# A change to a kernel

A Trainium2 kernel in Tile for eight cores. Each change is traced through the code before it is run; then its result is given, and at the end why.

## The inputs

From the reference program:

~~~python
kernel_name = 'mk_adj_resnorm_d2_adj_r2_7d6f2f'
~~~

The reference program's inputs, by name, type and shape, before any split over the cores:

~~~text
x: bfloat16 [2048, 512]
adj: bfloat16 [2048, 2048]
L0_gnn_W_seq: bfloat16 [512, 512]
L0_gnn_a1: bfloat16 [32]
L0_gnn_a2: bfloat16 [32]
L0_gnn_W_out: bfloat16 [512, 512]
L0_gnn_b_out: bfloat16 [512]
L1_gnn_W: bfloat16 [8, 512, 64]
L1_gnn_a1: bfloat16 [8, 64]
L1_gnn_a2: bfloat16 [8, 64]
L1_gnn_W1: bfloat16 [256, 512]
L1_gnn_b1: bfloat16 [256]
L1_gnn_W2: bfloat16 [128, 256]
L1_gnn_b2: bfloat16 [128]
L1_gnn_W3: bfloat16 [256, 128]
L1_gnn_b3: bfloat16 [256]
L1_gnn_W4: bfloat16 [512, 256]
L1_gnn_b4: bfloat16 [512]
~~~

## The kernel

This version passes the check below.

~~~python
import contextlib
import concourse.bass as bass
import concourse.tile as tile
from concourse import mybir
from concourse.masks import make_identity
from concourse.kernels.custom_comms.mesh import tile_mesh_alltoall_device
from concourse.kernels.custom_comms.subchip_allgather import get_dma_mask_from_physical
from concourse.libnrt import PhysicalAddress
from concourse.replica_groups import logical_to_physical_core_id
BF = mybir.dt.bfloat16
F32 = mybir.dt.float32
A = mybir.AluOpType
AF = mybir.ActivationFunctionType
COMPUTE = {
    mybir.EngineType.PE, mybir.EngineType.DVE, mybir.EngineType.Activation, mybir.EngineType.Pool,
}
GROUPS = [list(range(8))]
N = 2048
D = 512
NT = N // 128
CLAMP = 40.0
EPS = 1e-5
PLAN0 = (
    "D0 xS0 D5 xS1 D7 D9 P0 xS2 M5 xS3 D3 A1 E5 M7 M9 E7 A2 P3 E0 M1 E9 A8 D4 E1 M2 A6 "
    "M4 E2 P8 E3 D10 E4 D12 A16 M6 M12 A15 E6 P10 E8 M16 E12 A18 D17 E16 D13 M17 A11 M18 P15 E17 E10 "
    "A20 M13 E18 M11 E13 A25 D14 E11 D23 P20 E15 M14 A26 M23 E14 A21 M25 E23 D19 P26 E25 A24 D27 E20 M19 A30 "
    "M27 E19 M24 E27 P21 E26 A22 M30 E24 D31 xT0 xT1 A29 xT2 xV xT3 E30 M22 P31 D28 xC0 E21 xC1 M29 xC2 E22 "
    "xC3 M28 E29 xF E28 xG E31 "
)
PLAN1 = (
    "A3 D6 D0 M6 A1 P3 M0 E6 D2 A4 E0 M1 D9 E1 A11 M4 P2 E3 M9 A7 E4 D15 E9 D13 A5 M15 "
    "P11 E2 M7 E15 A8 M5 E7 D10 A14 E5 M8 P13 E11 M10 E8 M14 E10 D12 E14 M12 E13 E12 "
)
def input_shard_spec():
    return {"x": (("core_a", "core_b", "hbm"), None)}
def kernel(tc, ins, outs):
    nc = tc.nc
    out = outs[0]
    with (
        tc.sbuf_pool(name="const", bufs=1) as cp,
        tc.sbuf_pool(name="work", bufs=1) as wp,
        tc.sbuf_pool(name="ring", bufs=4) as rp,
        tc.psum_pool(name="acc", bufs=1) as ap_,
        tc.psum_pool(name="ps", bufs=4) as pp,
    ):
        ident = cp.tile([128, 128], BF, name="ident")
        x_sb = cp.tile([128, 2, D], BF, name="x_sb")
        w0 = cp.tile([128, 4, D], BF, name="w0")
        wo = cp.tile([128, 4, D], BF, name="wo")
        w1g = cp.tile([128, 4, 8, 64], BF, name="w1g")
        m1t = cp.tile([128, 4, 256], BF, name="m1t")
        m2t = cp.tile([128, 2, 128], BF, name="m2t")
        m3t = cp.tile([128, 1, 256], BF, name="m3t")
        m4t = cp.tile([128, 2, 512], BF, name="m4t")
        adjT = cp.tile([128, NT, N], BF, name="adjT")
        av1 = cp.tile([128, 2, 4], BF, name="av1")
        bo = cp.tile([1, D], BF, name="bo")
        b4 = cp.tile([1, D], BF, name="b4")
        b123 = cp.tile([128, 5], BF, name="b123")
        bias = cp.tile([128, 5], F32, name="bias")
        ones = cp.tile([1, 128], BF, name="ones")
        col1 = cp.tile([128, 1], BF, name="col1")
        wz = cp.tile([128, 512], BF, name="wz")
        nc.vector.memset(wz[:], 0.0)
        make_identity(nc, ident[:])
        nc.vector.memset(ones[:], 1.0)
        nc.vector.memset(col1[:], 1.0)
        def warm(n, after=None):
            src = wz[:] if after is None else after
            t = pp.tile([128, 512], F32, name="warm", tag="warm", bufs=1)
            for _ in range(n):
                nc.tensor.matmul(t[:], lhsT=wz[:, 0:128], rhs=src, start=True, stop=True, skip_group_check=True)
        warm(12)
        arow = cp.tile([1, 2, 32], BF, name="arow")
        for i, nm in enumerate(("L0_gnn_a1", "L0_gnn_a2")):
            nc.scalar.dma_start(arow[:, i, :], ins[nm][:].unsqueeze(0))
        nc.scalar.preload_act_table_set("natural_log_exp_and_others")
        def adj_load(j0, j1):
            nc.sync.dma_start_transpose(adjT[:, j0:j1, :], ins["adj"][:, j0 * 128 : j1 * 128])
        def late_loads():
            for kt in range(4):
                nc.sync.dma_start(
                    w1g[:, kt], ins["L1_gnn_W"][:, kt * 128 : kt * 128 + 128, :].rearrange("h p d -> p h d")
                )
            with nc.allow_non_contiguous_dma(reason="small vectors"):
                for i, nm in enumerate(("L1_gnn_a1", "L1_gnn_a2")):
                    nc.sync.dma_start(av1[:, i], ins[nm][:, :].flatten().rearrange("(q p) -> p q", p=128))
                nc.sync.dma_start(b123[:, 0:2], ins["L1_gnn_b1"][:].rearrange("(m p) -> p m", p=128))
                nc.sync.dma_start(b123[:, 2:3], ins["L1_gnn_b2"][:].unsqueeze(1))
                nc.sync.dma_start(b123[:, 3:5], ins["L1_gnn_b3"][:].rearrange("(m p) -> p m", p=128))
            nc.sync.dma_start(wo[:], ins["L0_gnn_W_out"][:, :].rearrange("(k p) f -> p k f", p=128))
            nc.sync.dma_start(bo[:], ins["L0_gnn_b_out"][:].unsqueeze(0))
            nc.sync.dma_start(b4[:], ins["L1_gnn_b4"][:].unsqueeze(0))
        ab0 = cp.tile([128, 4, 32], BF, name="ab0")
        ab1 = cp.tile([128, 4, 16], BF, name="ab1")
        sel = cp.tile([128, 2, 128], BF, name="sel")
        epsc = cp.tile([128, 1], F32, name="epsc")
        nc.vector.memset(sel[:], 0.0)
        for i in range(2):
            for g in range(4):
                o = (g // 2) * 4 + 2 * i + g % 2
                nc.vector.memset(sel[32 * g : 32 * g + 32, i, o : o + 121 : 40], 1.0)
        nc.vector.memset(ab1[:], 0.0)
        nc.vector.memset(epsc[:], EPS)
        f1 = ab1[:].rearrange("p a b -> p (a b)")
        def early_vectors(arow):
            arep = cp.tile([1, 2, 4, 32], BF, name="arep")
            nc.vector.tensor_copy(arep[:], arow[:].unsqueeze(2).to_broadcast([1, 2, 4, 32]))
            ac = pp.tile([128, 2], F32, name="ac", tag="ps")
            for i in range(2):
                nc.tensor.matmul(
                    ac[:, i : i + 1], lhsT=arep[:, i].rearrange("p a b -> p (a b)"), rhs=ones[:, 0:1],
                    start=True, stop=True,
                )
            acs = cp.tile([128, 2], F32, name="acs")
            nc.vector.tensor_copy(acs[:], ac[:])
            t0 = cp.tile([128, 128], BF, name="abt")
            nc.vector.tensor_scalar(t0[:], sel[:, 0, :], acs[:, 0:1], None, A.mult)
            nc.vector.scalar_tensor_tensor(
                ab0[:].rearrange("p a b -> p (a b)"), sel[:, 1, :], acs[:, 1:2], t0[:], A.mult, A.add
            )
        def late_vectors():
            nc.vector.tensor_copy(bias[:], b123[:])
            for i in range(2):
                for g in range(2):
                    o = 2 * g + i
                    nc.vector.tensor_copy(f1[64 * g : 64 * g + 64, o : o + 61 : 20], av1[64 * g : 64 * g + 64, i, :])
        def transpose_weight(w, name):
            wT = wp.tile([128, 4, D], BF, name=name + "T", tag="wT")
            for q in range(4):
                t = pp.tile([128, 4, 128], BF, name="tp", tag="ps")
                for kt in range(4):
                    nc.tensor.transpose(t[:, kt, :], w[:, kt, q * 128 : q * 128 + 128], ident[:])
                cpy = nc.vector.tensor_copy if q % 2 == 0 else nc.scalar.copy
                cpy(wT[:, q, :], t[:].rearrange("p a b -> p (a b)"))
            return wT
        def fold_sums(wT, ab, ncol):
            ps = pp.tile([128, 4, ncol], F32, name="fold", tag="ps")
            for kt in range(4):
                for q in range(4):
                    nc.tensor.matmul(
                        ps[:, kt, :], lhsT=wT[:, q, kt * 128 : kt * 128 + 128], rhs=ab[:, q, :],
                        start=(q == 0), stop=(q == 3),
                    )
            return ps
        def fold_copy(ps, ncol, name):
            wa = cp.tile([128, 4, ncol], BF, name=name + "A")
            nc.vector.tensor_copy(wa[:], ps[:])
            return wa
        def fold(wT, ab, ncol, name):
            return fold_copy(fold_sums(wT, ab, ncol), ncol, name)
        def transpose_rows(src, name, evac=None):
            dst = wp.tile([128, 4, 2, 128], BF, name=name, tag="tr", bufs=2)
            for rb in range(2):
                t = pp.tile([128, 4, 128], BF, name="tp", tag="ps")
                for k in range(4):
                    nc.tensor.transpose(t[:, k, :], src(rb, k), ident[:])
                if evac is not None:
                    evac(dst[:, :, rb, :], t[:])
                elif rb == 0:
                    nc.vector.tensor_copy(dst[:, :, rb, :], t[:])
                else:
                    nc.scalar.copy(dst[:, :, rb, :], t[:])
            return dst
        def project(xT, w, get_wa, nh, name):
            width = 32 + 2 * nh
            snd = wp.tile([128, 8, 2, width], F32, name=name + "snd", tag="snd")
            rcv = cp.tile([128, 8, 2, width], F32, name=name + "rcv")
            sb = snd[:].rearrange("p s b w -> p (s b w)").bitcast(BF).rearrange("p (s b w) -> p s b w", s=8, b=2)
            wa = None
            for rb in range(2):
                ps = pp.tile([128, D], F32, name="proj", tag="ps")
                for k in range(4):
                    nc.tensor.matmul(ps[:], lhsT=xT[:, k, rb, :], rhs=w[:, k, :], start=(k == 0), stop=(k == 3))
                v = ps[:].rearrange("p (s c) -> p s c", s=8)
                if rb == 0:
                    nc.vector.tensor_copy(sb[:, :, rb, 0:64], v)
                    wa = get_wa()
                else:
                    nc.scalar.copy(sb[:, :, rb, 0:64], v)
            ss = pp.tile([128, 2, 8, 2 * nh], F32, name="score", tag="ps")
            for rb in range(2):
                for k in range(4):
                    nc.tensor.matmul(ss[:, rb], lhsT=xT[:, k, rb, :], rhs=wa[:, k, :], start=(k == 0), stop=(k == 3))
            nc.vector.tensor_copy(snd[:, :, :, 32:].rearrange("p s b w -> p b s w"), ss[:])
            tile_mesh_alltoall_device(
                tc,
                rcv[:].rearrange("p r b w -> p r (b w)"),
                snd[:].rearrange("p r b w -> p r (b w)"),
                replica_groups=GROUPS,
            )
            return rcv, sb
        def out_of_range(s2, nh, name):
            mx = wp.tile([128, 2], F32, name=name + "mx")
            bad = wp.tile([128, 1], BF, name=name + "bad")
            cnt = wp.tile([1, 1], mybir.dt.int32, name=name + "cnt")
            s2v = s2.rearrange("p j h -> p h j")
            nc.vector.tensor_reduce(mx[:, 0:1], s2v, mybir.AxisListType.XY, A.max)
            nc.vector.tensor_reduce(mx[:, 1:2], s2v, mybir.AxisListType.XY, A.min)
            nc.vector.tensor_scalar(mx[:, 1:2], mx[:, 1:2], -1.0, mx[:, 0:1], A.mult, A.max)
            nc.vector.tensor_scalar(bad[:], mx[:, 0:1], mx[:, 1:2], CLAMP, A.max, A.is_gt)
            t = pp.tile([1, 1], F32, name="cnt", tag="ps")
            nc.tensor.matmul(t[:], lhsT=bad[:], rhs=col1[:], start=True, stop=True)
            nc.vector.tensor_copy(cnt[:], t[:])
            return nc.values_load(cnt[:], min_val=0, max_val=128)
        def attend_true_max(rcv, nh, dh, layer, hid, name):
            r32 = rcv[:].rearrange("p r b w -> p (r b) w")
            rbf = rcv[:].rearrange("p r b w -> p (r b w)").bitcast(BF).rearrange("p (j w) -> p j w", j=NT)
            s1 = r32[:, :, 32 : 32 + nh]
            s2 = r32[:, :, 32 + nh : 32 + 2 * nh]
            big = 65500.0 if layer == 0 else 9e15
            at = (lambda h: bass.ds(h, 1)) if nh > 1 else (lambda h: slice(0, 1))
            parts = [wp.tile([128, NT], BF, name=name + "sp%d" % i) for i in range(3)]
            rest = wp.tile([128, NT], F32, name=name + "rest")
            s1h = wp.tile([128, NT], F32, name=name + "s1h")
            seq = wp.tile([128, NT, dh], BF, name=name + "seq")
            with tc.For_i(0, nh, 1) if nh > 1 else contextlib.nullcontext(0) as h:
                nc.vector.tensor_copy(rest[:].unsqueeze(2), s2[:, :, at(h)])
                nc.vector.tensor_copy(s1h[:].unsqueeze(2), s1[:, :, at(h)])
                nc.vector.tensor_copy(
                    seq[:], rbf[:, :, bass.ds(h * dh, dh)] if nh > 1 else rbf[:, :, 0:dh]
                )
                for i in range(3):
                    nc.vector.tensor_copy(parts[i][:], rest[:])
                    if i < 2:
                        nc.vector.tensor_tensor(rest[:], rest[:], parts[i][:], A.subtract)
                S2 = [rp.tile([128, 1024], F32, name="S2" + name, tag="ep", bufs=3) for _ in range(2)]
                for c in range(4):
                    ub = pp.tile([128, 512], F32, name="ub", tag="ps")
                    for j in range(4):
                        for i in range(3):
                            nc.tensor.matmul(
                                ub[:, j * 128 : j * 128 + 128],
                                lhsT=parts[i][:, 4 * c + j : 4 * c + j + 1].to_broadcast([128, 128]),
                                rhs=ident[:], start=(i == 0), stop=(i == 2),
                            )
                    nc.vector.tensor_copy(S2[c // 2][:, c % 2 * 512 : c % 2 * 512 + 512], ub[:])
                with tc.For_i(0, NT, 1) as it:
                    an = rp.tile([128, N], BF, name="t" + name, tag="e", bufs=8)
                    nc.sync.dma_start(an[:], ins["adj"][bass.ds(it * 128, 128), :])
                    m = wp.tile([128, 7], F32, name="fm", tag="fm")
                    nc.vector.tensor_copy(m[:, 6:7], s1h[:, bass.ds(it, 1)])
                    es = []
                    for c in range(2):
                        e = rp.tile([128, 1024], F32, name="t" + name, tag="e", bufs=8)
                        f = rp.tile([128, 1024], F32, name="t" + name, tag="e", bufs=8)
                        ac = an[:, c * 1024 : c * 1024 + 1024]
                        nc.vector.tensor_scalar(f[:], S2[c][:], m[:, 6:7], None, A.add)
                        nc.vector.scalar_tensor_tensor(e[:], f[:], 0.2, f[:], A.mult, A.max)
                        if layer:
                            nc.vector.tensor_scalar(f[:], ac, 0.0, None, A.is_gt)
                            nc.vector.tensor_scalar(f[:], f[:], big, -big, A.mult, A.add)
                        else:
                            nc.vector.tensor_scalar(f[:], ac, big, -big, A.mult, A.add)
                        nc.vector.tensor_tensor(e[:], e[:], f[:], A.add)
                        nc.vector.tensor_reduce(m[:, c : c + 1], e[:], mybir.AxisListType.X, A.max)
                        es.append(e)
                    nc.vector.tensor_scalar(m[:, 0:1], m[:, 0:1], m[:, 1:2], -1.0, A.max, A.mult)
                    p = rp.tile([128, N], BF, name="e" + name, tag="e", bufs=8)
                    for c in range(2):
                        nc.scalar.activation(
                            p[:, c * 1024 : c * 1024 + 1024], es[c][:], AF.Exp, bias=m[:, 0:1], accum_out=m[:, 2 + c : 3 + c]
                        )
                    nc.vector.tensor_tensor(m[:, 4:5], m[:, 2:3], m[:, 3:4], A.add)
                    nc.vector.reciprocal(m[:, 5:6], m[:, 4:5])
                    pT = rp.tile([128, NT, 128], BF, name="e" + name, tag="ep", bufs=3)
                    for q in range(4):
                        t = pp.tile([128, 4, 128], BF, name="tp", tag="ps")
                        for k in range(4):
                            jt = 4 * q + k
                            nc.tensor.transpose(t[:, k, :], p[:, jt * 128 : jt * 128 + 128], ident[:])
                        nc.vector.tensor_copy(pT[:, 4 * q : 4 * q + 4, :], t[:])
                    o = pp.tile([128, dh], F32, name="fo", tag="ps")
                    for jt in range(NT):
                        nc.tensor.matmul(
                            o[:], lhsT=pT[:, jt, :], rhs=seq[:, jt, :], start=(jt == 0), stop=(jt == NT - 1)
                        )
                    nc.vector.tensor_scalar(hid[:, bass.ds(it, 1), at(h), :], o[:].unsqueeze(1).unsqueeze(1), m[:, 5:6], None, A.mult)
        def attend(rcv, nh, dh, plan, hid, hr, name, nwarm, hooks=None):
            r32 = rcv[:].rearrange("p r b w -> p (r b) w")
            rbf = rcv[:].rearrange("p r b w -> p (r b w)").bitcast(BF).rearrange("p (j w) -> p j w", j=NT)
            s1 = r32[:, :, 32 : 32 + nh]
            s2 = r32[:, :, 32 + nh : 32 + 2 * nh]
            s12c = wp.tile([128, NT, 2 * nh], F32, name=name + "s12c")
            ucol = wp.tile([128, NT, nh], BF, name=name + "ucol")
            wcol = wp.tile([128, NT, nh], F32, name=name + "wcol")
            nwcol = wp.tile([128, NT, nh], F32, name=name + "nwcol")
            es2 = wp.tile([128, NT, nh], F32, name=name + "es2")
            el2 = wp.tile([128, NT, nh], F32, name=name + "el2")
            V = wp.tile([128, NT, nh, dh + 1], BF, name=name + "V", tag="V")
            L = wp.tile([128, NT, nh, dh + 1], BF, name=name + "L", tag="L")
            U = [wp.tile([128, N], BF, name=name + "U%d" % h, tag="U%d" % h) for h in range(nh)]
            s12 = r32[:, :, 32 : 32 + 2 * nh]
            nc.vector.tensor_scalar(s12c[:], s12, CLAMP, -CLAMP, A.min, A.max)
            s1c, s2c = s12c[:, :, 0:nh], s12c[:, :, nh : 2 * nh]
            nc.scalar.activation(ucol[:], s1c, AF.Exp, scale=0.8)
            nc.scalar.activation(wcol[:], s2c, AF.Exp, scale=-0.8)
            nc.vector.tensor_scalar(nwcol[:], wcol[:], -1.0, None, A.mult)
            nc.scalar.activation(es2[:], s2c, AF.Exp)
            nc.scalar.activation(el2[:], s2c, AF.Exp, scale=0.2)
            thirds = ((0, 8, nc.vector.tensor_copy), (8, 12, nc.scalar.copy), (12, 16, nc.vector.tensor_copy))
            halves = ((0, 8, nc.vector.tensor_copy), (8, 16, nc.scalar.copy))
            for h in range(nh):
                for j0, j1, cpy in halves if h else thirds:
                    ub = pp.tile([128, (j1 - j0) * 128], BF, name="ub", tag="ps")
                    for j in range(j0, j1):
                        nc.tensor.transpose(
                            ub[:, (j - j0) * 128 : (j - j0) * 128 + 128],
                            ucol[:, j, h : h + 1].to_broadcast([128, 128]), ident[:],
                        )
                    cpy(U[h][:, j0 * 128 : j1 * 128], ub[:])
            for dst, f in ((V, es2), (L, el2)):
                nc.gpsimd.tensor_tensor(
                    dst[:, :, :, 0:dh], rbf[:, :, 0:64].rearrange("p j (h d) -> p j h d", h=nh),
                    f[:].unsqueeze(3).to_broadcast([128, NT, nh, dh]), A.mult,
                )
                nc.gpsimd.tensor_copy(dst[:, :, :, dh : dh + 1], f[:].unsqueeze(3))
            far = out_of_range(s2, nh, name)
            acc = ap_.tile([128, 3, 512], F32, name="acc", tag="acc")
            cell = nh * (dh + 1)
            started = set()
            def accumulate(lhs, rhs, h, last):
                for ib in range(NT):
                    b, c = divmod(ib, 7)
                    o = c * cell + h * (dh + 1)
                    nc.tensor.matmul(
                        acc[:, b, o : o + dh + 1], lhsT=lhs[:, ib * 128 : ib * 128 + 128], rhs=rhs,
                        start=b not in started, stop=last, skip_group_check=True,
                    )
                    started.add(b)
            tokens = plan.split()
            units = {}
            pool_last = [int(t[1:]) for t in tokens if t[0] == "P"][-1]
            with tc.manual_schedule(engines=COMPUTE):
                for pos, token in enumerate(tokens):
                    if token[0] == "x":
                        hooks[token]()
                        continue
                    op, k = token[0], int(token[1:])
                    jt, h = divmod(k, nh)
                    if op in "AD":
                        tag, bufs = ("ep", 3) if "P%d" % k in tokens else ("e", 8)
                        e = units[k] = rp.tile([128, N], BF, name=tag + name, tag=tag, bufs=bufs)
                        if op == "A":
                            nc.scalar.activation(e[:], U[h][:], AF.Relu, bias=nwcol[:, jt, h : h + 1])
                        else:
                            nc.vector.tensor_scalar(e[:], U[h][:], wcol[:, jt, h : h + 1], None, A.max)
                    elif op in "MP":
                        eng = nc.gpsimd if op == "P" else nc.vector
                        eng.tensor_tensor(units[k][:], units[k][:], adjT[:, jt, :], A.mult)
                        if k == pool_last:
                            nc.gpsimd.memset(hr[:, 0, 0, 0:1], 0.0)
                    else:
                        if "A%d" % k in tokens:
                            accumulate(adjT[:, jt, :], L[:, jt, h, :], h, False)
                        accumulate(units[k], V[:, jt, h, :], h, pos == len(tokens) - 1)
            warm(nwarm, units[int(tokens[-1][1:])][:, 0:512])
            for b in range(3):
                n = min(7, NT - 7 * b)
                v = acc[:, b, 0 : n * cell].rearrange("p (i h d) -> p i h d", i=n, h=nh)
                rec = wp.tile([128, 7, nh, 1], F32, name=name + "rec%d" % b)
                nc.vector.reciprocal(rec[:, :n], v[:, :, :, dh : dh + 1])
                nc.vector.tensor_tensor(
                    hid[:, 7 * b : 7 * b + n], v[:, :, :, 0:dh], rec[:, :n].to_broadcast([128, n, nh, dh]), A.mult
                )
            with tc.If(far > 0, preferred_fallthrough_block=False):
                attend_true_max(rcv, nh, dh, 0 if nh == 2 else 1, hid, name)
        def to_rows(hid, hr, name, evac=None):
            tile_mesh_alltoall_device(
                tc, hr[:], hid[:].rearrange("p (s b) h d -> p s b (h d)", b=2), "R P S b c -> S P b R c",
                replica_groups=GROUPS,
            )
            return transpose_rows(
                lambda rb, k: hr[:, rb, 2 * k : 2 * k + 2, :].rearrange("p a b -> p (a b)"), name + "hT", evac
            )
        def moments(r):
            st = wp.tile([128, 6], F32, name="bnst", tag="bnst", bufs=2)
            mv = wp.tile([128, 2], F32, name="bnmv", tag="bnmv", bufs=2)
            nc.vector.bn_stats(st[:], r)
            nc.vector.bn_aggr(mv[:], st[:])
            return mv
        def inv_std(mv):
            ln = wp.tile([128, 1], F32, name="bnln", tag="bnln", bufs=2)
            rs = wp.tile([128, 1], F32, name="bnrs", tag="bnrs", bufs=2)
            nc.scalar.activation(ln[:], mv[:, 1:2], AF.Ln, bias=epsc[:])
            nc.scalar.activation(rs[:], ln[:], AF.Exp, scale=-0.5)
            return rs
        def layernorm(r, dst):
            mv = moments(r)
            rs = inv_std(mv)
            nc.vector.tensor_scalar(dst, r, mv[:, 0:1], rs[:], A.subtract, A.mult)
        with tc.manual_schedule(engines={mybir.EngineType.SP}):
            nc.sync.dma_start(w0[:], ins["L0_gnn_W_seq"][:, :].rearrange("(k p) f -> p k f", p=128))
            nc.sync.dma_start(x_sb[:], ins["x"][:, :].rearrange("(b p) f -> p b f", p=128))
            adj_load(0, 1)
            adj_load(1, 2)
            w0T = transpose_weight(w0[:], "w0")
            xT = transpose_rows(lambda rb, k: x_sb[:, rb, k * 128 : k * 128 + 128], "xT")
            early_vectors(arow)
            rcv0, snd0 = project(xT, w0[:], lambda: fold(w0T, ab0, 32, "w0"), 2, "l0")
            stage = adjT[:, NT - 2 : NT, :].rearrange("p j (i c) -> p (j i c)", c=256).rearrange("p (i c) -> p i c", c=256)
            nc.sync.dma_start(stage, ins["adj"][:, 256:512].rearrange("(i p) c -> p i c", p=128))
            for j in range(4, 12, 2):
                adj_load(j, j + 2)
            nc.sync.dma_start_transpose(m1t[:], ins["L1_gnn_W1"][:, :])
            nc.sync.dma_start_transpose(m2t[:], ins["L1_gnn_W2"][:, :])
            nc.sync.dma_start_transpose(m3t[:], ins["L1_gnn_W3"][:, :])
            nc.sync.dma_start_transpose(m4t[:], ins["L1_gnn_W4"][:, :])
            adj_load(12, 14)
        warm(4, snd0[:, :, 0, 0:64])
        w1v = w1g[:].rearrange("p k h d -> p k (h d)")
        wa1 = []
        def stage_transpose(q):
            jt, c = divmod(q, 2)
            t = late_ps["s%d" % q] = pp.tile([128, 1024], BF, name="tp", tag="ps")
            for i in range(8):
                nc.tensor.transpose(
                    t[:, i * 128 : i * 128 + 128], stage[:, 8 * c + i, jt * 128 : jt * 128 + 128], ident[:]
                )
        def stage_copy(q):
            jt, c = divmod(q, 2)
            if q == 0:
                stage_transpose(0)
                stage_transpose(1)
            elif q == 2:
                stage_transpose(2)
                stage_transpose(3)
            nc.scalar.copy(adjT[:, 2 + jt, c * 1024 : c * 1024 + 1024], late_ps["s%d" % q][:])
            if q == 3:
                with tc.manual_schedule(engines={mybir.EngineType.SP}):
                    adj_load(NT - 2, NT)
                    late_loads()
        w1T = wp.tile([128, 4, D], BF, name="w1T", tag="wT")
        late_ps = {}
        def late_transpose(q):
            t = late_ps[q] = pp.tile([128, 4, 128], BF, name="tp", tag="ps")
            for kt in range(4):
                nc.tensor.transpose(t[:, kt, :], w1v[:, kt, q * 128 : q * 128 + 128], ident[:])
        def late_copy(q):
            nc.scalar.copy(w1T[:, q, :], late_ps[q][:].rearrange("p a b -> p (a b)"))
        def late_fold():
            late_ps["f"] = fold_sums(w1T, ab1, 16)
        def late_fold_copy():
            wa1.append(fold_copy(late_ps["f"], 16, "w1"))
        hooks0 = {"xV": late_vectors, "xF": late_fold, "xG": late_fold_copy}
        for q in range(4):
            hooks0["xS%d" % q] = lambda q=q: stage_copy(q)
            hooks0["xT%d" % q] = lambda q=q: late_transpose(q)
            hooks0["xC%d" % q] = lambda q=q: late_copy(q)
        hr = [cp.tile([128, 2, 8, 64], BF, name="hr%d" % i) for i in range(2)]
        hb0 = wp.tile([128, NT, 2, 32], BF, name="hb0")
        attend(rcv0, 2, 32, PLAN0, hb0, hr[0], "l0", 14, hooks0)
        x1 = wp.tile([128, 2, D], F32, name="x1")
        x1b = wp.tile([128, 2, D], BF, name="x1b")
        with tc.manual_schedule(engines={mybir.EngineType.PE, mybir.EngineType.DVE, mybir.EngineType.Activation}):
            hT = to_rows(hb0, hr[0], "l0")
            ys = []
            for rb in range(2):
                y = pp.tile([128, D], F32, name="y", tag="ps")
                nc.tensor.matmul(y[:], lhsT=ones[:], rhs=bo[:], start=True, stop=False)
                for k in range(4):
                    nc.tensor.matmul(y[:], lhsT=hT[:, k, rb, :], rhs=wo[:, k, :], start=False, stop=(k == 3))
                ys.append(y)
            warm(14, hT[:, :, 1, :])
            exs = [wp.tile([128, D], F32, name="ex%d" % rb) for rb in range(2)]
            zs = [wp.tile([128, D], F32, name="z%d" % rb) for rb in range(2)]
            for rb in range(2):
                nc.scalar.activation(exs[rb][:], ys[rb][:], AF.Exp)
            def residual(rb):
                nc.vector.scalar_tensor_tensor(zs[rb][:], exs[rb][:], 1.0, x_sb[:, rb, :], A.min, A.add)
                nc.vector.scalar_tensor_tensor(zs[rb][:], ys[rb][:], 0.0, zs[rb][:], A.max, A.add)
            residual(0)
            m0 = moments(zs[0][:])
            residual(1)
            r0 = inv_std(m0)
            shift = wp.tile([128, 1], F32, name="shift")
            nc.vector.tensor_scalar(shift[:], m0[:, 0:1], r0[:], -1.0, A.mult, A.mult)
            nc.scalar.activation(x1b[:, 0, :], zs[0][:], AF.Identity, bias=shift[:], scale=r0[:])
            m1 = moments(zs[1][:])
            r1 = inv_std(m1)
            x1T = wp.tile([128, 4, 2, 128], BF, name="x1T", tag="tr", bufs=2)
            def turn(rb):
                t = pp.tile([128, 4, 128], BF, name="tp", tag="ps")
                for k in range(4):
                    nc.tensor.transpose(t[:, k, :], x1b[:, rb, k * 128 : k * 128 + 128], ident[:])
                nc.vector.tensor_copy(x1T[:, :, rb, :], t[:])
            nc.vector.tensor_scalar(x1b[:, 1, :], zs[1][:], m1[:, 0:1], r1[:], A.subtract, A.mult)
            turn(0)
            turn(1)
            rcv1, snd1 = project(x1T, w1v, lambda: wa1[0], 1, "l1")
        for rb, (m, r) in enumerate(((m0, r0), (m1, r1))):
            nc.gpsimd.tensor_scalar(x1[:, rb, :], zs[rb][:], m[:, 0:1], r[:], A.subtract, A.mult)
        warm(10, snd1[:, :, 0, 0:64])
        hid1 = wp.tile([128, NT, 1, 64], BF, name="hid1")
        attend(rcv1, 1, 64, PLAN1, hid1, hr[1], "l1", 10)
        def elu_evac(dst, src):
            e = wp.tile([128, 512], F32, name="eh", tag="eh", bufs=2)
            e = e[:].rearrange("p (a b) -> p a b", a=4)
            nc.scalar.activation(e, src, AF.Exp)
            nc.vector.tensor_scalar(e, e, -1.0, 0.0, A.add, A.min)
            nc.vector.tensor_tensor(dst, src, e, A.max)
        def fill(n):
            t = pp.tile([128, 512], F32, name="warm", tag="warm", bufs=1)
            for _ in range(n):
                nc.tensor.matmul(t[:, 0:128], lhsT=wz[:, 0:128], rhs=wz[:, 0:128], start=True, stop=True, skip_group_check=True)
        o1 = wp.tile([128, 2, 2, 128], BF, name="o1")
        o2 = wp.tile([128, 1, 2, 128], BF, name="o2")
        o3 = wp.tile([128, 2, 2, 128], BF, name="o3")
        x1lo = wp.tile([128, 2, D], BF, name="x1lo")
        yo = wp.tile([128, 2, D], BF, name="yo")
        with tc.manual_schedule(engines={mybir.EngineType.PE, mybir.EngineType.DVE, mybir.EngineType.Activation}):
            ym = [pp.tile([128, D], F32, name="y2", tag="ps") for _ in range(2)]
            for rb in range(2):
                nc.vector.tensor_tensor(x1lo[:, rb, :], x1[:, rb, :], x1b[:, rb, :], A.subtract)
                nc.tensor.matmul(ym[rb][:], lhsT=ones[:], rhs=b4[:], start=True, stop=False)
                nc.tensor.matmul(ym[rb][:], lhsT=ident[:], rhs=x1b[:, rb, :], start=False, stop=False)
            for rb in range(2):
                nc.tensor.matmul(ym[rb][:], lhsT=ident[:], rhs=x1lo[:, rb, :], start=False, stop=False)
            eT = to_rows(hid1, hr[1], "l1", elu_evac)
            mlp = ap_.tile([128, 3, 512], F32, name="mlp", tag="acc")
            def dense(nk, nm, wT, src, rb, bank, at):
                for m in range(nm):
                    for k in range(nk):
                        nc.tensor.matmul(
                            mlp[:, bank, at + 128 * m : at + 128 * m + 128], lhsT=wT[:, k, m * 128 : m * 128 + 128],
                            rhs=src[:, k, rb, :], start=(k == 0), stop=(k == nk - 1), skip_group_check=True,
                        )
            def relu(dst, rb, m, bank, at, bcol, on_act):
                ps = mlp[:, bank, at + 128 * m : at + 128 * m + 128]
                bcol += m
                if on_act:
                    nc.scalar.activation(dst[:, m, rb, :], ps, AF.Relu, bias=bias[:, bcol : bcol + 1])
                else:
                    nc.vector.tensor_scalar(dst[:, m, rb, :], ps, bias[:, bcol : bcol + 1], 0.0, A.add, A.max)
            def close(rb):
                for k in range(2):
                    nc.tensor.matmul(ym[rb][:], lhsT=o3[:, k, rb, :], rhs=m4t[:, k, :], start=False, stop=(k == 1))
            def apply(rb, mv, rs):
                for c in range(2):
                    v = slice(c * 256, c * 256 + 256)
                    nc.vector.tensor_scalar(yo[:, rb, v], ym[rb][:, v], mv[:, 0:1], rs[:], A.subtract, A.mult)
            fill(20)
            dense(4, 2, m1t, eT, 0, 0, 0)
            relu(o1, 0, 0, 0, 0, 0, True)
            relu(o1, 0, 1, 0, 0, 0, False)
            fill(6)
            dense(2, 1, m2t, o1, 0, 0, 256)
            relu(o2, 0, 0, 0, 256, 2, False)
            dense(4, 2, m1t, eT, 1, 1, 0)
            relu(o1, 1, 0, 1, 0, 0, True)
            dense(1, 2, m3t, o2, 0, 2, 0)
            relu(o3, 0, 0, 2, 0, 3, True)
            relu(o3, 0, 1, 2, 0, 3, False)
            relu(o1, 1, 1, 1, 0, 0, False)
            fill(6)
            close(0)
            dense(2, 1, m2t, o1, 1, 1, 256)
            relu(o2, 1, 0, 1, 256, 2, True)
            mv0 = moments(ym[0][:])
            dense(1, 2, m3t, o2, 1, 2, 256)
            relu(o3, 1, 0, 2, 256, 3, True)
            rs0 = inv_std(mv0)
            relu(o3, 1, 1, 2, 256, 3, False)
            close(1)
            apply(0, mv0, rs0)
            mv1 = moments(ym[1][:])
            rs1 = inv_std(mv1)
            apply(1, mv1, rs1)
        H = D // 2
        every = adjT[:, 0:4, :].rearrange("p j (r c f) -> p (j r c) f", r=2, c=4).rearrange("p (c r) f -> p c r f", c=4)
        yv = yo[:].rearrange("p b (c f) -> p (b c) f", c=2)
        with tc.collective(replica_groups=GROUPS, sems=4, shared_outs=[every]) as cc:
            for arm in tc.SwitchCoreId([mybir.EngineType.Pool], n=256):
                rank = arm.logical % 8
                phys = [
                    logical_to_physical_core_id(arm.logical - rank + r, arm.node_id_4 & 1, trn_type="TRN2")
                    for r in range(8)
                ]
                root = PhysicalAddress.from_phys(phys[0])
                masks = [get_dma_mask_from_physical(p, phys[0]) for p in phys]
                for c in range(4 if rank else 0):
                    cc.remote_dma(
                        every[:, c, rank], yv[:, c, :], remote_sem=cc.sems[c], pid=root.pnc, routing_id=root.rid,
                        dma_engine_mask=masks[rank],
                    )
                if rank == 0:
                    cc.wait_entry_barrier(synchronizes=[every])
                    for c in range(4):
                        cc.wait_inc(cc.sems[c], sum(m.bit_count() for m in masks[1:]), acquire=[every[:, c]])
        for rb in range(2):
            nc.sync.dma_start(out[rb * 128 : rb * 128 + 128, :], yo[:, rb, :])
        ov = out[:, :].rearrange("(r b p) (c f) -> b c p r f", b=2, p=128, c=2)
        for c in range(4):
            nc.sync.dma_start(ov[c // 2, c % 2][:, 1:8, :], every[:, c, 1:8, :])
~~~

## The check

Each version is built for the chip and then run in the instruction-level simulator with its race detector on. The run must end, and the outputs must be finite and agree with the reference within bounds. A version can fail by a data race, a semaphore race, a deadlock, NaN or inf, wrong values, a read of memory that it has not written, or a refusal by the build. The simulator fills memory that was never written with NaN and refuses most reads of bytes that still belong to an earlier tile. Tile gives a tile its slot at its first write; tiles of one tag take their slots in the order in which the code first writes them, while other ready work may be reordered; a deadlock over slots is found when the kernel is built.

## Change 1, to the kernel above

~~~diff
--- before.py
+++ after.py
@@ -21,15 +21,14 @@
 CLAMP = 40.0
 EPS = 1e-5
 PLAN0 = (
-    "D0 xS0 D5 xS1 D7 D9 P0 xS2 M5 xS3 D3 A1 E5 M7 M9 E7 A2 P3 E0 M1 E9 A8 D4 E1 M2 A6 "
-    "M4 E2 P8 E3 D10 E4 D12 A16 M6 M12 A15 E6 P10 E8 M16 E12 A18 D17 E16 D13 M17 A11 M18 P15 E17 E10 "
-    "A20 M13 E18 M11 E13 A25 D14 E11 D23 P20 E15 M14 A26 M23 E14 A21 M25 E23 D19 P26 E25 A24 D27 E20 M19 A30 "
-    "M27 E19 M24 E27 P21 E26 A22 M30 E24 D31 xT0 xT1 A29 xT2 xV xT3 E30 M22 P31 D28 xC0 E21 xC1 M29 xC2 E22 "
-    "xC3 M28 E29 xF E28 xG E31 "
+    "D0 A2 D5 D1 D8 P0 xS0 M1 xS1 D3 E1 xS2 M5 xS3 M8 E5 A6 P2 E0 M3 E8 A10 D4 E3 M6 A12 "
+    "D13 E6 P10 D9 E2 M13 A7 M12 E13 M9 A14 E12 P4 E10 M7 E9 A15 M14 E7 D16 E14 A20 D11 D17 P16 E4 "
+    "M11 A23 M20 E11 M17 A21 E20 D19 P15 E17 E16 D25 A18 M21 M19 E21 A26 M18 E19 P23 E15 M25 E18 A29 M26 E25 "
+    "D22 A24 E26 xV D28 P29 E23 M22 A27 xW M24 E22 M28 E24 xY A30 M27 E28 E29 D31 E27 M30 M31 E30 E31 "
 )
 PLAN1 = (
-    "A3 D6 D0 M6 A1 P3 M0 E6 D2 A4 E0 M1 D9 E1 A11 M4 P2 E3 M9 A7 E4 D15 E9 D13 A5 M15 "
-    "P11 E2 M7 E15 A8 M5 E7 D10 A14 E5 M8 P13 E11 M10 E8 M14 E10 D12 E14 M12 E13 E12 "
+    "A1 D2 D6 M2 A0 P1 M6 E2 D11 A8 E6 D9 M11 A3 M8 E11 P0 E1 M9 A4 E8 D7 E9 D14 A5 D10 "
+    "M4 P3 E0 A12 M14 E4 M5 E14 A13 M12 E5 P7 M10 E3 E12 M13 E10 D15 E13 M15 E7 E15 "
 )
 def input_shard_spec():
     return {"x": (("core_a", "core_b", "hbm"), None)}
@@ -276,7 +275,7 @@
                             o[:], lhsT=pT[:, jt, :], rhs=seq[:, jt, :], start=(jt == 0), stop=(jt == NT - 1)
                         )
                     nc.vector.tensor_scalar(hid[:, bass.ds(it, 1), at(h), :], o[:].unsqueeze(1).unsqueeze(1), m[:, 5:6], None, A.mult)
-        def attend(rcv, nh, dh, plan, hid, hr, name, nwarm, hooks=None):
+        def attend(rcv, nh, dh, plan, hid, hr, name, nwarm, hooks=None, closing=None):
             r32 = rcv[:].rearrange("p r b w -> p (r b) w")
             rbf = rcv[:].rearrange("p r b w -> p (r b w)").bitcast(BF).rearrange("p (j w) -> p j w", j=NT)
             s1 = r32[:, :, 32 : 32 + nh]
@@ -318,10 +317,11 @@
             far = out_of_range(s2, nh, name)
             acc = ap_.tile([128, 3, 512], F32, name="acc", tag="acc")
             cell = nh * (dh + 1)
+            per = 7 if nh == 2 else 6
             started = set()
             def accumulate(lhs, rhs, h, last):
                 for ib in range(NT):
-                    b, c = divmod(ib, 7)
+                    b, c = divmod(ib, per)
                     o = c * cell + h * (dh + 1)
                     nc.tensor.matmul(
                         acc[:, b, o : o + dh + 1], lhsT=lhs[:, ib * 128 : ib * 128 + 128], rhs=rhs,
@@ -354,15 +354,28 @@
                         if "A%d" % k in tokens:
                             accumulate(adjT[:, jt, :], L[:, jt, h, :], h, False)
                         accumulate(units[k], V[:, jt, h, :], h, pos == len(tokens) - 1)
-            warm(nwarm, units[int(tokens[-1][1:])][:, 0:512])
-            for b in range(3):
-                n = min(7, NT - 7 * b)
-                v = acc[:, b, 0 : n * cell].rearrange("p (i h d) -> p i h d", i=n, h=nh)
-                rec = wp.tile([128, 7, nh, 1], F32, name=name + "rec%d" % b)
-                nc.vector.reciprocal(rec[:, :n], v[:, :, :, dh : dh + 1])
-                nc.vector.tensor_tensor(
-                    hid[:, 7 * b : 7 * b + n], v[:, :, :, 0:dh], rec[:, :n].to_broadcast([128, n, nh, dh]), A.mult
-                )
+                if closing is not None:
+                    closing()
+                warm(nwarm, units[int(tokens[-1][1:])][:, 0:512])
+                vs, recs = [], []
+                for b in range(3):
+                    n = min(per, NT - per * b)
+                    v = acc[:, b, 0 : n * cell].rearrange("p (i h d) -> p i h d", i=n, h=nh)
+                    rec = wp.tile([128, per, nh, 1], F32, name=name + "rec%d" % b)
+                    nc.vector.reciprocal(rec[:, :n], v[:, :, :, dh : dh + 1])
+                    vs.append((v, n))
+                    recs.append(rec)
+                for b in range(2):
+                    v, n = vs[b]
+                    nc.vector.tensor_tensor(
+                        hid[:, per * b : per * b + n], v[:, :, :, 0:dh], recs[b][:, :n].to_broadcast([128, n, nh, dh]), A.mult
+                    )
+                v, n = vs[2]
+                for i in range(n):
+                    for h in range(nh):
+                        nc.scalar.activation(
+                            hid[:, 2 * per + i, h, :], v[:, i, h, 0:dh], AF.Copy, scale=recs[2][:, i, h, :]
+                        )
             with tc.If(far > 0, preferred_fallthrough_block=False):
                 attend_true_max(rcv, nh, dh, 0 if nh == 2 else 1, hid, name)
         def to_rows(hid, hr, name, evac=None):
@@ -409,7 +422,6 @@
             adj_load(12, 14)
         warm(4, snd0[:, :, 0, 0:64])
         w1v = w1g[:].rearrange("p k h d -> p k (h d)")
-        wa1 = []
         def stage_transpose(q):
             jt, c = divmod(q, 2)
             t = late_ps["s%d" % q] = pp.tile([128, 1024], BF, name="tp", tag="ps")
@@ -438,59 +450,109 @@
                 nc.tensor.transpose(t[:, kt, :], w1v[:, kt, q * 128 : q * 128 + 128], ident[:])
         def late_copy(q):
             nc.scalar.copy(w1T[:, q, :], late_ps[q][:].rearrange("p a b -> p (a b)"))
-        def late_fold():
-            late_ps["f"] = fold_sums(w1T, ab1, 16)
-        def late_fold_copy():
-            wa1.append(fold_copy(late_ps["f"], 16, "w1"))
-        hooks0 = {"xV": late_vectors, "xF": late_fold, "xG": late_fold_copy}
+        def weight_mean():
+            t = late_ps["m"] = pp.tile([128, D], F32, name="wm", tag="ps")
+            for k in range(4):
+                nc.tensor.matmul(t[:], lhsT=mean512[:], rhs=w1v[:, k, :], start=(k == 0), stop=(k == 3))
+        def weight_mean_copy():
+            nc.scalar.copy(wmean[:], late_ps["m"][:])
+        def closing0():
+            for q in range(4):
+                late_transpose(q)
+            for q in range(4):
+                late_copy(q)
+            for rb in range(2):
+                nc.scalar.activation(
+                    xc[:, rb, :], x_sb[:, rb, :], AF.Identity, bias=shift1[:], scale=-1.0 / D, accum_out=xmean[:, rb : rb + 1]
+                )
+            for rb in range(2):
+                nc.scalar.activation(xc[:, rb, :], x_sb[:, rb, :], AF.Identity, bias=xmean[:, rb : rb + 1])
+            ps = fold_sums(w1T, ab1, 16)
+            nc.scalar.copy(wa[:], ps[:])
+            nc.scalar.copy(waf[:], ps[:])
+        wa = cp.tile([128, 4, 16], BF, name="wa")
+        waf = cp.tile([128, 4, 16], F32, name="waf")
+        mean512 = cp.tile([128, 128], BF, name="mean512")
+        nc.gpsimd.memset(mean512[:], 1.0 / D)
+        shift1 = cp.tile([128, 1], F32, name="shift1")
+        nc.gpsimd.memset(shift1[:], -1.0 / D)
+        wmean = cp.tile([128, D], F32, name="wmean")
+        xmean = cp.tile([128, 2], F32, name="xmean")
+        xc = cp.tile([128, 2, D], F32, name="xc")
+        hooks0 = {"xV": late_vectors, "xW": weight_mean, "xY": weight_mean_copy}
         for q in range(4):
             hooks0["xS%d" % q] = lambda q=q: stage_copy(q)
-            hooks0["xT%d" % q] = lambda q=q: late_transpose(q)
-            hooks0["xC%d" % q] = lambda q=q: late_copy(q)
         hr = [cp.tile([128, 2, 8, 64], BF, name="hr%d" % i) for i in range(2)]
         hb0 = wp.tile([128, NT, 2, 32], BF, name="hb0")
-        attend(rcv0, 2, 32, PLAN0, hb0, hr[0], "l0", 14, hooks0)
+        attend(rcv0, 2, 32, PLAN0, hb0, hr[0], "l0", 14, hooks0, closing0)
         x1 = wp.tile([128, 2, D], F32, name="x1")
         x1b = wp.tile([128, 2, D], BF, name="x1b")
+        x1lo = wp.tile([128, 2, D], BF, name="x1lo")
+        w1c = cp.tile([128, 4, D], BF, name="w1c")
+        def fill(n):
+            t = pp.tile([128, 512], F32, name="warm", tag="warm", bufs=1)
+            for _ in range(n):
+                nc.tensor.matmul(t[:, 0:128], lhsT=wz[:, 0:128], rhs=wz[:, 0:128], start=True, stop=True, skip_group_check=True)
         with tc.manual_schedule(engines={mybir.EngineType.PE, mybir.EngineType.DVE, mybir.EngineType.Activation}):
-            hT = to_rows(hb0, hr[0], "l0")
+            wam = pp.tile([128, 16], F32, name="wam", tag="ps")
+            for k in range(4):
+                nc.tensor.matmul(wam[:], lhsT=mean512[:], rhs=wa[:, k, :], start=(k == 0), stop=(k == 3))
+            wams = cp.tile([128, 16], F32, name="wams")
+            nc.vector.tensor_copy(wams[:], wam[:])
+            wac = cp.tile([128, 4, 16], BF, name="wac")
+            nc.vector.tensor_tensor(wac[:], waf[:], wams[:].unsqueeze(1).to_broadcast([128, 4, 16]), A.subtract)
             ys = []
             for rb in range(2):
                 y = pp.tile([128, D], F32, name="y", tag="ps")
                 nc.tensor.matmul(y[:], lhsT=ones[:], rhs=bo[:], start=True, stop=False)
+                ys.append(y)
+            hT = to_rows(hb0, hr[0], "l0")
+            nc.gpsimd.tensor_tensor(w1c[:], w1v, wmean[:].unsqueeze(1).to_broadcast([128, 4, D]), A.subtract)
+            for rb in range(2):
                 for k in range(4):
-                    nc.tensor.matmul(y[:], lhsT=hT[:, k, rb, :], rhs=wo[:, k, :], start=False, stop=(k == 3))
-                ys.append(y)
-            warm(14, hT[:, :, 1, :])
+                    nc.tensor.matmul(ys[rb][:], lhsT=hT[:, k, rb, :], rhs=wo[:, k, :], start=False, stop=(k == 3))
             exs = [wp.tile([128, D], F32, name="ex%d" % rb) for rb in range(2)]
-            zs = [wp.tile([128, D], F32, name="z%d" % rb) for rb in range(2)]
+            zs = [wp.tile([128, D], BF, name="z%d" % rb) for rb in range(2)]
             for rb in range(2):
                 nc.scalar.activation(exs[rb][:], ys[rb][:], AF.Exp)
-            def residual(rb):
-                nc.vector.scalar_tensor_tensor(zs[rb][:], exs[rb][:], 1.0, x_sb[:, rb, :], A.min, A.add)
-                nc.vector.scalar_tensor_tensor(zs[rb][:], ys[rb][:], 0.0, zs[rb][:], A.max, A.add)
-            residual(0)
-            m0 = moments(zs[0][:])
-            residual(1)
-            r0 = inv_std(m0)
-            shift = wp.tile([128, 1], F32, name="shift")
-            nc.vector.tensor_scalar(shift[:], m0[:, 0:1], r0[:], -1.0, A.mult, A.mult)
-            nc.scalar.activation(x1b[:, 0, :], zs[0][:], AF.Identity, bias=shift[:], scale=r0[:])
-            m1 = moments(zs[1][:])
-            r1 = inv_std(m1)
-            x1T = wp.tile([128, 4, 2, 128], BF, name="x1T", tag="tr", bufs=2)
-            def turn(rb):
+                nc.vector.scalar_tensor_tensor(xc[:, rb, :], ys[rb][:], 0.0, xc[:, rb, :], A.max, A.add)
+                nc.vector.scalar_tensor_tensor(zs[rb][:], exs[rb][:], 1.0, xc[:, rb, :], A.min, A.add)
+            zT = wp.tile([128, 4, 2, 128], BF, name="zT", tag="tr", bufs=2)
+            for rb in range(2):
+                fill(10)
                 t = pp.tile([128, 4, 128], BF, name="tp", tag="ps")
                 for k in range(4):
-                    nc.tensor.transpose(t[:, k, :], x1b[:, rb, k * 128 : k * 128 + 128], ident[:])
-                nc.vector.tensor_copy(x1T[:, :, rb, :], t[:])
-            nc.vector.tensor_scalar(x1b[:, 1, :], zs[1][:], m1[:, 0:1], r1[:], A.subtract, A.mult)
-            turn(0)
-            turn(1)
-            rcv1, snd1 = project(x1T, w1v, lambda: wa1[0], 1, "l1")
-        for rb, (m, r) in enumerate(((m0, r0), (m1, r1))):
-            nc.gpsimd.tensor_scalar(x1[:, rb, :], zs[rb][:], m[:, 0:1], r[:], A.subtract, A.mult)
-        warm(10, snd1[:, :, 0, 0:64])
+                    nc.tensor.transpose(t[:, k, :], zs[rb][:, k * 128 : k * 128 + 128], ident[:])
+                nc.scalar.copy(zT[:, :, rb, :], t[:])
+            mv = [moments(zs[rb][:]) for rb in range(2)]
+            rs = [inv_std(mv[rb]) for rb in range(2)]
+            snd1 = wp.tile([128, 8, 2, 34], F32, name="l1snd", tag="snd")
+            rcv1 = cp.tile([128, 8, 2, 34], F32, name="l1rcv")
+            sb = snd1[:].rearrange("p s b w -> p (s b w)").bitcast(BF).rearrange("p (s b w) -> p s b w", s=8, b=2)
+            ss = pp.tile([128, 2, 8, 2], F32, name="score", tag="ps")
+            pr = []
+            for rb in range(2):
+                ps = pp.tile([128, D], F32, name="proj", tag="ps")
+                for k in range(4):
+                    nc.tensor.matmul(ps[:], lhsT=zT[:, k, rb, :], rhs=w1c[:, k, :], start=(k == 0), stop=(k == 3))
+                for k in range(4):
+                    nc.tensor.matmul(ss[:, rb], lhsT=zT[:, k, rb, :], rhs=wac[:, k, :], start=(k == 0), stop=(k == 3))
+                pr.append(ps[:].rearrange("p (s c) -> p s c", s=8))
+            nc.vector.tensor_scalar(sb[:, :, 0, 0:64], pr[0], rs[0][:], None, A.mult)
+            nc.scalar.activation(sb[:, 0:4, 1, 0:64], pr[1][:, 0:4], AF.Copy, scale=rs[1][:])
+            nc.vector.tensor_scalar(sb[:, 4:8, 1, 0:64], pr[1][:, 4:8], rs[1][:], None, A.mult)
+            for rb in range(2):
+                nc.vector.tensor_scalar(snd1[:, :, rb, 32:], ss[:, rb], rs[rb][:], None, A.mult)
+            for rb in range(2):
+                nc.gpsimd.tensor_scalar(x1[:, rb, :], zs[rb][:], mv[rb][:, 0:1], rs[rb][:], A.subtract, A.mult)
+            tile_mesh_alltoall_device(
+                tc, rcv1[:].rearrange("p r b w -> p r (b w)"), snd1[:].rearrange("p r b w -> p r (b w)"),
+                replica_groups=GROUPS,
+            )
+            for rb in range(2):
+                nc.scalar.copy(x1b[:, rb, :], x1[:, rb, :])
+                nc.vector.tensor_tensor(x1lo[:, rb, :], x1[:, rb, :], x1b[:, rb, :], A.subtract)
+        warm(10, sb[:, :, 0, 0:64])
         hid1 = wp.tile([128, NT, 1, 64], BF, name="hid1")
         attend(rcv1, 1, 64, PLAN1, hid1, hr[1], "l1", 10)
         def elu_evac(dst, src):
@@ -499,19 +561,13 @@
             nc.scalar.activation(e, src, AF.Exp)
             nc.vector.tensor_scalar(e, e, -1.0, 0.0, A.add, A.min)
             nc.vector.tensor_tensor(dst, src, e, A.max)
-        def fill(n):
-            t = pp.tile([128, 512], F32, name="warm", tag="warm", bufs=1)
-            for _ in range(n):
-                nc.tensor.matmul(t[:, 0:128], lhsT=wz[:, 0:128], rhs=wz[:, 0:128], start=True, stop=True, skip_group_check=True)
         o1 = wp.tile([128, 2, 2, 128], BF, name="o1")
         o2 = wp.tile([128, 1, 2, 128], BF, name="o2")
         o3 = wp.tile([128, 2, 2, 128], BF, name="o3")
-        x1lo = wp.tile([128, 2, D], BF, name="x1lo")
         yo = wp.tile([128, 2, D], BF, name="yo")
         with tc.manual_schedule(engines={mybir.EngineType.PE, mybir.EngineType.DVE, mybir.EngineType.Activation}):
             ym = [pp.tile([128, D], F32, name="y2", tag="ps") for _ in range(2)]
             for rb in range(2):
-                nc.vector.tensor_tensor(x1lo[:, rb, :], x1[:, rb, :], x1b[:, rb, :], A.subtract)
                 nc.tensor.matmul(ym[rb][:], lhsT=ones[:], rhs=b4[:], start=True, stop=False)
                 nc.tensor.matmul(ym[rb][:], lhsT=ident[:], rhs=x1b[:, rb, :], start=False, stop=False)
             for rb in range(2):
@@ -587,8 +643,8 @@
                     cc.wait_entry_barrier(synchronizes=[every])
                     for c in range(4):
                         cc.wait_inc(cc.sems[c], sum(m.bit_count() for m in masks[1:]), acquire=[every[:, c]])
-        for rb in range(2):
-            nc.sync.dma_start(out[rb * 128 : rb * 128 + 128, :], yo[:, rb, :])
         ov = out[:, :].rearrange("(r b p) (c f) -> b c p r f", b=2, p=128, c=2)
         for c in range(4):
+            if c % 2 == 0:
+                nc.sync.dma_start(out[c * 64 : c * 64 + 128, :], yo[:, c // 2, :])
             nc.sync.dma_start(ov[c // 2, c % 2][:, 1:8, :], every[:, c, 1:8, :])
~~~

### Trace

**Step 1, the hunks in order.**
- `PLAN0` and `PLAN1` are reordered: tags "e" (8 slots) and "ep" (3). Hooks xT*, xC*, xF, xG go; xW, xY appear.
- `attend` gains `closing`. `per` is 7 or 6 and changes the acc bank split.
- Warm and normalisation move into the manual block. Bank 2 is normalised by ScalarE.
- `wa1` goes. `weight_mean`, `closing0` and tiles wa, waf, mean512, shift1, wmean, xmean, xc come in.
- `x1lo` and `fill` move up; w1c is new.
- The middle block is rewritten with centred weights, BF `zs`, hand-written projection, and x1b/x1lo after the exchange.
- Output DMAs are reordered.

**Step 2, PLAN0 completeness.** E tokens: 1 5 0 8 3 6 2 13 | 12 10 9 7 14 4 11 20 | 17 16 21 19 15 18 25 26 | 23 22 24 28 29 27 30 31. That is 32 distinct. P is 0, 2, 10, 4, 16, 15, 23, 29, and the other 24 have M. Each has A/D, then M/P, then E (late example: `D31 E27 M30 M31 E30 E31`).

**Step 3, PLAN0 slots.** Can a first write need a slot freed only later on in-order queues? For "ep": {0,2}; E0 leaves {2}; A10, D4 make {2,10,4}; E2, E10 leave {4}; A15, D16 make three; E4 precedes A23, giving {15,16,23}; E16, E15 leave {23}; A29 makes two. The peak is 3 of 3. For "e": D5 D1 D8 D3 is four; {12,13,9,7} in the middle; {21,19,25,18} later; {28,27,30} near the end. It never nears 8, so no cycle.

**Step 4, PLAN1.** E: 2 6 11 1 8 9 0 4 14 5 3 12 10 13 7 15, sixteen. P is 1, 0, 3, 7. "ep": {1,0}, A3 makes three, E1 frees one, D7 makes {0,3,7}. "e" peaks at 6 around `D14 A5 D10`/`A12`. It fits.

**Step 5, staged adjacency.** k = 4..7 read adjT rows 2 and 3. xS0 and xS1 write row 2, and M5 is written after them. M6 follows xS3, which fills the second half of row 3; P4 and M7 are later. The reload of rows 14..15 is traced in xS3, ahead of M28 and P29. `late_loads` also sits there, ahead of xV and xW.

**Step 6, acc banks.** For nh = 2, seven cells of 66 are 462 columns, with n = 7, 7, 2. For nh = 1, six cells of 65 are 390, with n = 6, 6, 4. `start=b not in started` sets the flag once per bank, and other columns find cleared bits and overwrite, as the Trainium skill's PSUM page describes. The output rows `2 * per + i` are 14..15 and 12..15, so all sixteen are covered.

**Step 7, bank conflict.** Might ScalarE read bank 2 while VectorE reads it? The only VectorE read there is the reciprocal that yields `recs[2]`, the scale operand. The products on banks 0 and 1 are elsewhere. In the projection, ScalarE reads `pr[1][:, 0:4]` and VectorE reads `pr[1][:, 4:8]` in one bank; Tile serialises two engines on one bank of a tensor.

**Step 8, closing0.** Four `tp` tiles take the four "ps" slots. The `wm` tile was released by xY's copy, and the stage tiles by `stage_copy`. `fold_sums` then waits for `late_copy(0)`, which ScalarE issues without needing the fold. ab1 is filled by xV, earlier. `warm` reads units[31] after E31, and release waits for every accessor.

**Step 9, algebra.** `accum_out` sums (-x/D - 1/D) over 512 columns: -mean(x) - 1. Then xc = x - mean(x) - 1. Adding max(y,0) and min(exp y, 1) gives x + elu(y) minus a row constant, which the layer norm removes. wmean is the column mean of W1 through a matmul with 1/512 (exact in bf16). z(W - mean) equals (z - mu)W, and scaling by rs completes it. wac is the same for the scores. Rounding z to BF costs about 2^-9 relative; x1 comes from that z, while x1lo still carries the rest of x1 past x1b. That error is of the output's own bf16 order.

**Step 10, PSUM slots in the middle block.** wam, y0, y1, tp make four; the second tp waits on wam, freed by `wams`. y0 and y1 are read before the zT transposes are consumed. ss and two proj tiles follow: three live. The open y groups sit in their own banks while transposes write others. ss row 1's start clears bits of row 0 only after row 0 has finished.

**Step 11, operands.** The GpSimd ops touch SBUF only: w1c, x1, memsets. `AF.Copy` gets a [128,1] fp32 scale, which ScalarE takes as a pointer. `bn_stats` on BF input: the Trainium skill gives no dtype limit, and VectorE converts inputs to fp32. Each STT has one PSUM tensor. New names: wa, waf are written in closing0; wmean in xY; mean512 by memset; all before the reads. `mv`/`rs` use two slots each.

**Step 12, SBUF space in bytes (32-byte padding).** const: 90,816 up to w0A, +2304 rcv0, +4096 hr, +384 wa/waf, +256, +32, +2048 wmean, +32, +4096 xc, +4096 w1c, +192, +2176 rcv1 = 110,528. work: wT, tr, snd 10,496; l0 set with V, L, U, seq and fm to 25,312; l1 set to 28,192; hb0 30,240; x1, x1b, x1lo 38,432; ex 42,528; z (now BF) 44,576; bn 44,832; hid1 46,880; eh 50,976; o1..o3 53,536; yo 55,584. ring: 11 × 4096 = 45,056. Total 211,168 against about 208 KiB (about 212,800), leaving about 1,650. It fits, narrowly; what the called collective helpers allocate is not printed.

**Step 13, x1b and the exit.** ScalarE's `x1b` copy waits on GpSimd's x1, which is written before the exchange and depends only on zs, mv and rs: no cycle. Output slices for c = 0, 2 are rows 0:128 and 128:256 with yo 0 and 1, and `every` rows 1..7 are disjoint.

**Step 14, weighing.** No fault was found. The riskiest items are the margin of about 1,650 bytes and the shared `pr[1]` bank, the latter closed by Tile's bank ordering. Slots close by the counts in steps 3 and 4. The forecast is a pass, with a build refusal for space as the main remaining risk.

Verdict before the run: it passes the check (chance of passing: 75 in 100).

### Result

The version passed the check.

## Why change 1 passed

A near version deadlocked:

~~~text
concourse.bass_interp.DeadlockException: Deadlock detected!
Tile ub_1420 (needed by I-1391, BassTileConditionalBlock from kernel.py::379) is waiting for a slot of tag 'ps' of pool 'ps' (bufs=4); only 1 of that tag's slots is held (by fold_1346), but this control-flow block can't start until as many are free as its body uses.
If the tiles on a line above must be live at the same time, raise bufs= for their tag or give some of them another tag.
Core 0, ins I-1564, InstMatmult from kernel.py::496 deadlocked waiting for instruction I-1538, InstMatmult from kernel.py::274 to start in instruction I-1564
[cut]
~~~

From that version to this one:

~~~diff
--- before.py
+++ after.py
@@ -468,5 +468,9 @@
             for rb in range(2):
                 nc.scalar.activation(xc[:, rb, :], x_sb[:, rb, :], AF.Identity, bias=xmean[:, rb : rb + 1])
-            late_ps["f"] = fold_sums(w1T, ab1, 16)
+            ps = fold_sums(w1T, ab1, 16)
+            nc.scalar.copy(wa[:], ps[:])
+            nc.scalar.copy(waf[:], ps[:])
+        wa = cp.tile([128, 4, 16], BF, name="wa")
+        waf = cp.tile([128, 4, 16], F32, name="waf")
         mean512 = cp.tile([128, 128], BF, name="mean512")
         nc.gpsimd.memset(mean512[:], 1.0 / D)
@@ -491,5 +495,4 @@
                 nc.tensor.matmul(t[:, 0:128], lhsT=wz[:, 0:128], rhs=wz[:, 0:128], start=True, stop=True, skip_group_check=True)
         with tc.manual_schedule(engines={mybir.EngineType.PE, mybir.EngineType.DVE, mybir.EngineType.Activation}):
-            wa = fold_copy(late_ps["f"], 16, "w1")
             wam = pp.tile([128, 16], F32, name="wam", tag="ps")
             for k in range(4):
@@ -498,5 +501,5 @@
             nc.vector.tensor_copy(wams[:], wam[:])
             wac = cp.tile([128, 4, 16], BF, name="wac")
-            nc.vector.tensor_tensor(wac[:], late_ps["f"][:], wams[:].unsqueeze(1).to_broadcast([128, 4, 16]), A.subtract)
+            nc.vector.tensor_tensor(wac[:], waf[:], wams[:].unsqueeze(1).to_broadcast([128, 4, 16]), A.subtract)
             ys = []
             for rb in range(2):
~~~

The easiest place to break was the "ps" tag (`bufs=4`) across the branch `with tc.If(far > 0, ...)` in `attend`. Its body `attend_true_max` takes "ps" tiles: `ub`, `tp`, `fo`. The deciding rule comes from the message: a control-flow block "can't start until as many are free as its body uses", so even one slot held across it can block it.

In this version `closing0` runs before the branch. It ends with `ps = fold_sums(w1T, ab1, 16)`, then `nc.scalar.copy(wa[:], ps[:])` and `nc.scalar.copy(waf[:], ps[:])`. Both readers of the PSUM tile therefore precede the branch, and only the SBUF tiles `wa` and `waf` cross it.

The near version stored `late_ps["f"]` instead and read it after the branch, in `fold_copy(late_ps["f"], 16, "w1")` and in the `wac` subtraction. The slot could not be released until the `wac` subtraction, which needs `wams` and so `wam`, a "ps" tile that the code first writes after the block's own "ps" tiles and that therefore takes its slot after theirs, while the block waited for the slot. The message names the holder, `fold_1346`, and the waiter, `ub_1420`, needed by a `BassTileConditionalBlock` from line 379. By the hunk headers that line is this `tc.If`, and the two versions first differ below it. `waf` is F32, so the subtraction still starts from unrounded sums.

On a chip. No chip run of this version is shown, and a pass in the simulator leaves that open.

The trace in hindsight. The forecast was right, but the deciding point was never tested. Step 8 follows the fold tile only up to its wait for `late_copy(0)`, and no step asks how many "ps" slots are free at the `tc.If`. Step 14's "Slots close by the counts in steps 3 and 4" covers only tags "e" and "ep".

Step 4 is false: `"e" peaks at 6`. The largest live set is 4, 14, 5, 10, 12 at `A12`, which is five. Step 11's `Each STT has one PSUM tensor` is also false: the one that writes `zs[rb]` reads `exs[rb]` and `xc`, both in SBUF. It does no harm, since the limit is at most one PSUM tensor input.

The space sum of step 12 recounts to 211,168 bytes, leaving about 1,650. The pass settles its doubt about unprinted helper allocations, and step 11's open point on `bn_stats` with BF input as far as the simulator goes. Step 7's shared bank rests on Tile's ordering.

To carry over. When a change carries a PSUM tile past a Tile conditional whose body uses the same tag, check that the tile's last reader stands before the conditional, and count the free slots at its entry as well as inside straight-line code.
